# A change to a kernel

A Trainium2 kernel in Tile. Each change is traced through the code before it is run; then its result is given, and at the end why.

## The inputs

From the reference program:

~~~python
kernel_name = 'mk_conv_seq_d4_conv_nhwc64_106bd7'
~~~

The reference program's inputs, by name, type and shape:

~~~text
x: float32 [4, 64, 64, 64]
L0_conv_Wq: float32 [64, 64]
L0_conv_bq: float32 [64]
L0_conv_Wk: float32 [64, 64]
L0_conv_bk: float32 [64]
L0_conv_Wv: float32 [64, 64]
L0_conv_bv: float32 [64]
L0_conv_gamma: float32 [1]
L1_conv_ln1_g: float32 [64]
L1_conv_ln1_b: float32 [64]
L1_conv_pw1_w: float32 [64, 256]
L1_conv_pw1_b: float32 [256]
L1_conv_dw_w: float32 [3, 3, 1, 256]
L1_conv_dw_b: float32 [256]
L1_conv_sca_w: float32 [128, 128]
L1_conv_sca_b: float32 [128]
L1_conv_pw2_w: float32 [128, 64]
L1_conv_pw2_b: float32 [64]
L1_conv_beta: float32 [1, 1, 1, 64]
L1_conv_ln2_g: float32 [64]
L1_conv_ln2_b: float32 [64]
L1_conv_pw3_w: float32 [64, 256]
L1_conv_pw3_b: float32 [256]
L1_conv_pw4_w: float32 [128, 64]
L1_conv_pw4_b: float32 [64]
L1_conv_gamma: float32 [1, 1, 1, 64]
L3_conv_g_W: float32 [64, 32]
L3_conv_g_b: float32 [32]
L3_conv_phi_W: float32 [64, 32]
L3_conv_phi_b: float32 [32]
L3_conv_theta_W: float32 [64, 32]
L3_conv_theta_b: float32 [32]
L3_conv_w_W: float32 [32, 64]
L3_conv_w_b: float32 [64]
L3_conv_gamma: float32 [64]
L3_conv_beta: float32 [64]
~~~

## The kernel

This version passes the check below. Parts that the changes do not touch are left out, as marked.

~~~python
from contextlib import ExitStack
import concourse.bass as bass
import concourse.tile as tile
from concourse import mybir
from concourse.masks import make_identity
from concourse._compat import with_exitstack
F32 = mybir.dt.float32
AF = mybir.ActivationFunctionType
ALU = mybir.AluOpType
AX = mybir.AxisListType
PSUM = bass.MemoryType.PSUM
@with_exitstack
def general_path(ctx: ExitStack, tc: tile.TileContext, a: dict, out: bass.AP):
    nc = tc.nc
    B, H, W, C = a["x"].shape
    N = H * W
    assert (B, H, W, C) == (4, 64, 64, 64)
    EPS1, EPS3 = 1e-6, 1e-3
    const = ctx.enter_context(tc.tile_pool(name="const", bufs=1))
    keep = ctx.enter_context(tc.tile_pool(name="keep", bufs=1))
    big = ctx.enter_context(tc.tile_pool(name="big", bufs=3))
    xp = ctx.enter_context(tc.tile_pool(name="xp", bufs=3))
    wk = ctx.enter_context(tc.tile_pool(name="wk", bufs=8))
    vp = ctx.enter_context(tc.tile_pool(name="vp", bufs=1))
    sm = ctx.enter_context(tc.tile_pool(name="sm", bufs=3))
    pp = ctx.enter_context(tc.tile_pool(name="pp", bufs=2, space=PSUM))
    pa = ctx.enter_context(tc.tile_pool(name="pa", bufs=2, space=PSUM))
    def new_ps():
        return pp.tile([128, 1024], F32, tag="ps", name="ps")
    def new_acc():
        return pa.tile([128, 1024], F32, tag="acc", name="acc")
    def new_wk():
        return wk.tile([128, 1024], F32, tag="wk", name="wk")
    def new_big():
        return big.tile([128, 66 * 66], F32, tag="big", name="big")
    def new_x():
        return xp.tile([128, 32 * 65], F32, tag="x", name="x")[:, 0:2048]
    def new_xp():
        t = xp.tile([128, 32 * 65], F32, tag="x", name="x")
        return t.rearrange("p (w h) -> p w h", h=65)
# ... lines 41 to 43 left out
    xr = keep.tile([128, 2, N], F32, name="xr")
    wy = keep.tile([128, 2, W, C], F32, name="wy")
# ... lines 46 to 50 left out
    ident = const.tile([128, 128], F32, name="ident")
    make_identity(nc, ident)
    jmat = const.tile([128, 128], F32, name="jmat")
# ... lines 54 to 56 left out
    cmat = const.tile([128, 128], F32, name="cmat")
    nc.vector.tensor_sub(cmat, ident, jmat)
    bnmat = const.tile([128, 128], F32, name="bnmat")
    nc.gpsimd.memset(bnmat, 1.0 / (B * N))
    ones = const.tile([128, 64], F32, name="ones")
    nc.gpsimd.memset(ones, 1.0)
    eps1 = const.tile([128, 1], F32, name="eps1")
    nc.gpsimd.memset(eps1, EPS1)
    eps3 = const.tile([128, 1], F32, name="eps3")
# ... lines 66 to 83 left out
    rows = const.tile([n_rows, 128], F32, name="rows")
# ... lines 85 to 97 left out
    vec = const.tile([128, n_rows], F32, name="vec")
# ... lines 99 to 104 left out
    def V(nm, i=0, lo=0, hi=128):
        k = col[nm] + i
        return vec[lo:hi, k : k + 1]
    gam0 = const.tile([128, 1], F32, name="gam0")
# ... lines 109 to 111 left out
    def bcast_rows(nm):
        n = a[nm].shape[0]
        t = const.tile([128, n], F32, name="bc_" + nm)
        nc.gpsimd.dma_start(
            out=t, in_=a[nm].rearrange("(o n) -> o n", o=1).to_broadcast([128, n])
        )
        return t
# ... lines 119 to 123 left out
    def load2(nm):
        n = a[nm].shape[1]
        t = const.tile([128, n], F32, name="w_" + nm)
        for d in range(2):
            nc.gpsimd.dma_start(out=t[64 * d : 64 * d + 64, :], in_=a[nm])
        return t
# ... lines 130 to 133 left out
    def doubled(nm):
        n = a[nm].shape[1]
        t = const.tile([128, 2, 64], F32, name="d_" + nm)
        if n < 64:
            nc.gpsimd.memset(t, 0.0)
        for d in range(2):
            for e in range(2):
                nc.gpsimd.dma_start(out=t[64 * d : 64 * d + 64, e, 0:n], in_=a[nm])
        return t.rearrange("p e n -> p (e n)")
# ... lines 143 to 146 left out
    sca = const.tile([128, 128], F32, name="sca")
    nc.gpsimd.dma_start(out=sca, in_=a["L1_conv_sca_w"])
    pw2 = const.tile([128, C], F32, name="pw2")
    nc.gpsimd.dma_start(out=pw2, in_=a["L1_conv_pw2_w"])
    pw4 = const.tile([128, C], F32, name="pw4")
    nc.gpsimd.dma_start(out=pw4, in_=a["L1_conv_pw4_w"])
    www = const.tile([128, 65], F32, name="www")
# ... lines 154 to 157 left out
    diag = const.tile([128, 9, 128], F32, name="diag")
    for k in range(9):
        nc.vector.tensor_scalar_mul(diag[:, k, :], ident, V("L1_conv_dw_w", 2 * k))
    pwb = const.tile([128, 2, 2], F32, name="pwb")
# ... lines 162 to 168 left out
    resb = const.tile([128, 2], F32, name="resb")
# ... lines 170 to 172 left out
        xs = [new_x(), new_x()]
# ... lines 174 to 184 left out
    def tok(x, s, j):
        if len(x.shape) == 3:
            return x[64 * s : 64 * s + 64, bass.ts(j, 8), 0:64]
        return x[64 * s : 64 * s + 64, bass.ts(j, 512)]
    def layer0(x):
# ... lines 190 to 198 left out
        v = vp.tile([128, 32, C], F32, tag="v", name="v")
# ... lines 200 to 215 left out
        before = None
        for t in range(33):
            now = None
            if t < 32:
                e = [new_wk() for _ in range(4)]
                nmx = sm.tile([128, 4], F32, tag="nmx", name="nmx")
                sums = sm.tile([128, 4], F32, tag="sums", name="sums")
                vq = sm.tile([128, 4, C], F32, tag="vq", name="vq")
# ... lines 224 to 248 left out
            if now:
                nm = sm.tile([128, 1], F32, tag="nm", name="nm")
                nc.vector.tensor_reduce(nm, nmx, AX.X, ALU.min)
                wr = sm.tile([128, 4], F32, tag="wr", name="wr")
                act(wr, nmx, AF.Exp, bias=nm, scale=-1.0)
                tot = sm.tile([128, 1], F32, tag="tot", name="tot")
                prod = sm.tile([128, 4], F32, tag="prod", name="prod")
                stt(prod, sums, 1.0, wr, ALU.mult, ALU.mult, accum_out=tot)
                rec = sm.tile([128, 1], F32, tag="rec", name="rec")
# ... lines 258 to 265 left out
        for i in range(2):
            xs = x[:, bass.ts(i, 1024)]
            stt(xs, acc[i], gam0, xs, ALU.mult, ALU.add)
    def norm(x, g):
        y = new_xp()
        for j in range(4):
            ps = new_ps()
            xs = x[:, bass.ts(j, 512)]
            mm(ps[:, 0:512], cmat, xs, start=True, stop=True)
            t = new_wk()
            act(t[:, 0:512], ps[:, 0:512], AF.Square)
            mm(ps[:, 512:1024], jmat, t[:, 0:512], start=True, stop=True)
            act(t[:, 512:1024], ps[:, 512:1024], AF.Sqrt, bias=eps1)
            nc.vector.reciprocal(t[:, 0:512], t[:, 512:1024])
            stt(
                y[:, bass.ts(j, 8), 0:64],
                ps[:, 0:512].rearrange("p (w h) -> p w h", h=H),
                g,
                t[:, 0:512].rearrange("p (w h) -> p w h", h=H),
                ALU.mult,
                ALU.mult,
            )
        return y
    def layer1(x):
# ... lines 290 to 316 left out
        ysum = sm.tile([128, 4], F32, tag="ysum", name="ysum")
# ... lines 318 to 347 left out
        ytot = sm.tile([128, 1], F32, tag="ytot", name="ytot")
# ... lines 349 to 351 left out
        ch = sm.tile([128, 1], F32, tag="ch", name="ch")
        nc.vector.tensor_scalar(ch, ps[:, 0:1], 1.0 / N, V("L1_conv_sca_b"), ALU.mult, ALU.add)
        pw2s = sm.tile([128, C], F32, tag="pw2s", name="pw2s")
# ... lines 355 to 397 left out
    def neg_max(nmr, lhs, rhs, chunks):
        mx = sm.tile([128, 8, 4], F32, tag="mx", name="mx")
# ... lines 400 to 405 left out
        nm = sm.tile([128, 8], F32, tag="nm8", name="nm8")
# ... lines 407 to 410 left out
    def layer2(x, b):
# ... lines 412 to 421 left out
        def maxima(ib):
            nmr = sm.tile([8, 128], F32, tag="nmr", name="nmr")
            neg_max(
                nmr,
                lambda r, ic: ko[0:64, bass.ts(ic, 128)],
                lambda r, jc: ko[0:64, bass.ts(jc, 512)],
                range(8 * ib, 8 * ib + 8),
            )
            nc.sync.dma_start(
                out=qm[64:65, bass.ts(ib, 1024)].rearrange("o (t n) -> o t n", t=8), in_=nmr
            )
# ... lines 433 to 480 left out
    def layer3(b):
# ... lines 482 to 502 left out
        gx = vp.tile([128, 32, 33], F32, tag="gx", name="gx")
# ... lines 504 to 519 left out
        def maxima(nb):
            nmr = sm.tile([8, 128], F32, tag="nmr", name="nmr")
# ... lines 522 to 534 left out
        for nb in range(4):
# ... lines 536 to 570 left out
            for r in range(2):
# ... lines 572 to 576 left out
                rec = sm.tile([128, 8], F32, tag="rec8", name="rec8")[p0 : p0 + 64, :]
# ... lines 578 to 584 left out
    xs = None
# ... lines 586 to 592 left out
    def channel_mean(src):
        ps = new_ps()
        for bp in range(2):
            part = sm.tile([128, C], F32, tag="part", name="part")
            nc.vector.tensor_reduce(part, src(bp).rearrange("p w c -> p c w"), AX.X, ALU.add)
            mm(ps[:, 0:C], bnmat, part, start=bp == 0, stop=bp == 1)
        return ps[:, 0:C]
    mean = const.tile([128, C], F32, name="mean")
    nc.vector.tensor_copy(mean, channel_mean(lambda bp: wy[:, bp]))
    def squares(bp):
        nc.vector.tensor_sub(wy[:, bp], wy[:, bp], mean.unsqueeze(1).to_broadcast([128, W, C]))
        t = new_big()[:, 0:N].rearrange("p (w c) -> p w c", c=C)
        act(t, wy[:, bp], AF.Square)
        return t
    scale = const.tile([128, C], F32, name="scale")
# ... lines 608 to 621 left out
LO, HI = 1e-26, 1e26
@with_exitstack
def fast_path(ctx: ExitStack, tc: tile.TileContext, a: dict, out: bass.AP, bad):
    nc = tc.nc
    B, H, W, C = a["x"].shape
    N = H * W
    assert (B, H, W, C) == (4, 64, 64, 64)
    EPS1, EPS3 = 1e-6, 1e-3
    const = ctx.enter_context(tc.tile_pool(name="const", bufs=1))
    keep = ctx.enter_context(tc.tile_pool(name="keep", bufs=1))
    big = ctx.enter_context(tc.tile_pool(name="big", bufs=5))
    ep = ctx.enter_context(tc.tile_pool(name="ep", bufs=6))
    tp = ctx.enter_context(tc.tile_pool(name="tp", bufs=2))
    xn = ctx.enter_context(tc.tile_pool(name="xn", bufs=1))
    sm = ctx.enter_context(tc.tile_pool(name="sm", bufs=2))
    pp = ctx.enter_context(tc.tile_pool(name="pp", bufs=1, space=PSUM))
    PW = 65
    PS = pp.tile([128, 4096], F32, name="PS")
    turn_of = {"slots": [0, 1, 2, 3], "ps": 0, "acc": 0, "banks": 0, "bank": 0}
    def new_bank():
        if not turn_of["banks"]:
            turn_of["ps"] += 1
            return 2 * turn_of["slots"][(turn_of["ps"] - 1) % len(turn_of["slots"])]
        turn_of["bank"] += 1
        return (turn_of["bank"] - 1) % turn_of["banks"]
    def take_banks(n):
        turn_of["banks"], turn_of["bank"] = n, 0
    def new_ps():
        if turn_of["banks"]:
            if turn_of["bank"] % turn_of["banks"] == turn_of["banks"] - 1:
                turn_of["bank"] += 1
            k = new_bank(), new_bank()
            return PS[:, 512 * k[0] : 512 * k[0] + 1024]
        s = turn_of["slots"][turn_of["ps"] % len(turn_of["slots"])]
        turn_of["ps"] += 1
        return PS[:, bass.ts(s, 1024)]
    def piece():
        if turn_of["banks"]:
            return PS[:, bass.ts(new_bank(), 512)]
        return new_ps()[:, 0:512]
    def take_slots(*slots):
        turn_of["slots"], turn_of["ps"], turn_of["banks"] = list(slots), 0, 0
    def new_acc():
        turn_of["acc"] += 1
        return PS[:, bass.ts(6 + turn_of["acc"] % 2, 512)]
    def new_e(name="e"):
        return ep.tile([128, 2048], F32, tag="e", name=name)
    def new_t(name="t"):
        return tp.tile([128, 1024], F32, tag="t", name=name)
    def new_big(name):
        return big.tile([128, 4096], F32, tag="big", name=name)
    def new_pad(name="pad"):
        return big.tile([128, 66 * PW + 2], F32, tag="pad", name=name, bufs=1)
# ... lines 675 to 677 left out
    X = keep.tile([128, B, 2048], F32, name="X")
# ... lines 679 to 681 left out
    def fetch_x(b, queues):
        if b % 2 == 0:
            fetch_x.both = new_big("xr")
        t = fetch_x.both[:, bass.ts(b % 2, 2048)].rearrange("p (q n) -> p q n", n=128)
        src = a["x"][b].rearrange(by_rows, p=2, q=16)
        for lo, hi in parts[b > 0]:
            for p in range(2):
                queues[p].dma_start(out=t[64 * p : 64 * p + 64, lo:hi], in_=src[p, :, lo:hi])
        rows_x.append(t)
    busy = new_t("busy")[:, 0:128]
    nc.vector.memset(busy, 0.0)
    def keep_busy(n):
        for _ in range(n):
            mm(PS[:, 2560:2688], busy, busy, start=True, stop=True)
    keep_busy(4)
    qk = const.tile([64, 128], F32, name="qk")
    nc.scalar.dma_start(out=qk[:, 0:64], in_=a["L0_conv_Wq"])
    nc.sync.dma_start(out=qk[:, 64:128], in_=a["L0_conv_Wk"])
    bq = const.tile([64, 1], F32, name="bq")
    nc.gpsimd.dma_start(out=bq, in_=a["L0_conv_bq"].rearrange("(n o) -> n o", o=1))
    fetch_x(0, (nc.sync, nc.scalar))
    gam0 = const.tile([128, 1], F32, name="gam0")
# ... lines 704 to 706 left out
    ident = const.tile([128, 128], F32, name="ident")
    make_identity(nc, ident)
    def blocks(nm, weight, n_out, places, width):
        t = const.tile([128, width], F32, name=nm)
        nc.gpsimd.memset(t, 0.0)
        for s, o in places:
            nc.gpsimd.dma_start(out=t[64 * s : 64 * s + 64, o : o + n_out], in_=a[weight])
        return t
    wv = blocks("wv", "L0_conv_Wv", 64, [(0, 0), (1, 64)], 128)
    def bcast_rows(nm):
        n = a[nm].shape[0]
        t = const.tile([128, n], F32, name="bc_" + nm)
        nc.gpsimd.dma_start(
            out=t, in_=a[nm].rearrange("(o n) -> o n", o=1).to_broadcast([128, n])
        )
        return t
# ... lines 723 to 751 left out
    vec = const.tile([128, n_rows], F32, name="vec")
    for b in range(1, B):
        fetch_x(b, (nc.sync, nc.sync))
    def V(nm, i=0, lo=0, hi=128):
        k = col[nm] + i
        return vec[lo:hi, k : k + 1]
    gb = bcast_rows("L3_conv_g_b")
    pw1 = blocks("pw1", "L1_conv_pw1_w", 256, [(0, 0), (1, 0)], 256)
    sca = const.tile([128, 128], F32, name="sca")
    nc.gpsimd.dma_start(out=sca, in_=a["L1_conv_sca_w"])
    pw2 = const.tile([128, C], F32, name="pw2")
    nc.gpsimd.dma_start(out=pw2, in_=a["L1_conv_pw2_w"])
    pw3 = blocks("pw3", "L1_conv_pw3_w", 256, [(0, 0), (1, 0)], 256)
    pw4 = const.tile([128, C], F32, name="pw4")
# ... lines 766 to 769 left out
    wo = const.tile([128, C], F32, name="wo")
    for k in range(4):
        nc.gpsimd.dma_start(out=wo[32 * k : 32 * k + 32, :], in_=a["L3_conv_w_W"])
    wq = const.tile([128, 128], F32, name="wq")
    bqk = const.tile([128, 1], F32, name="bqk")
    cmat = const.tile([128, 128], F32, name="cmat")
    nc.gpsimd.memset(cmat, 0.0)
    jsel = const.tile([128, 32], F32, name="jsel")
# ... lines 778 to 781 left out
    eps1 = const.tile([128, 1], F32, name="eps1")
    nc.gpsimd.memset(eps1, EPS1)
    eps3 = const.tile([128, 1], F32, name="eps3")
    nc.gpsimd.memset(eps3, EPS3)
    ones = const.tile([128, 64], F32, name="ones")
    nc.gpsimd.memset(ones, 1.0)
    half = const.tile([128, 256], F32, name="half")
    sel4 = const.tile([128, 32], F32, name="sel4")
    pwb = const.tile([128, 2, 2], F32, name="pwb")
    resb = const.tile([128, 2], F32, name="resb")
# ... lines 792 to 852 left out
    sums0 = const.tile([128, B, 32], F32, name="sums0")
    sums2 = const.tile([128, B, 32], F32, name="sums2")
    inv3 = const.tile([128, 2 * B + 1], F32, name="inv3")
    bst = const.tile([128, B, 2, 2, 6], F32, name="bst")
    good, counted = const.tile([128, 4], F32, name="good"), [0]
    cnt = const.tile([1, 1], F32, name="cnt")
    def inside(i, v, lo, hi):
        n = v.shape[1]
        counted[0] += 128 * n
        t = sm.tile([128, 128], F32, tag="inside", name="inside", bufs=1)
        nc.vector.tensor_scalar(t[:, 0:n], v, lo, None, ALU.is_ge)
        nc.vector.scalar_tensor_tensor(
            t[:, 0:n], v, hi, t[:, 0:n], ALU.is_le, ALU.mult, accum_out=good[:, i : i + 1]
        )
    def load_x(b):
        for lo, hi in ((0, 8), (8, 16)) if b else parts[0]:
            ps, n = new_ps(), 128 * (hi - lo)
            for i in range(lo, hi):
                nc.tensor.transpose(ps[:, bass.ts(i - lo, 128)], rows_x[b][:, i, :], ident)
            cut = 0 if b and lo == 8 else n // 2 if lo == 8 else n
            for copy, c0, c1 in ((nc.scalar.copy, 0, cut), (nc.vector.tensor_copy, cut, n)):
                if c0 < c1:
                    copy(X[:, b, 128 * lo + c0 : 128 * lo + c1], ps[:, c0:c1])
            yield 3.0
    def tok(x, s, j):
        return x[64 * s : 64 * s + 64, bass.ts(j, 512)]
    items, due = [], {}
    def at(i, fn):
        due.setdefault(i, []).append(fn)
    class Lane:
        def __init__(self):
            self.now, self.next, self.gens = 0.0, 0.0, []
        def add(self, *gens):
            if not self.gens:
                self.next = self.now
            self.gens += gens
        def step(self):
            try:
                self.next = max(self.next, self.now - 8.0) + next(self.gens[0])
            except StopIteration:
                self.gens.pop(0)
        def tick(self, us):
            self.now += us
            while self.gens and self.next <= self.now:
                self.step()
        def drain(self):
            while self.gens:
                self.step()
# ... lines 901 to 904 left out
    def project0(b):
# ... lines 906 to 909 left out
        for j, w in once if b else ((0, "q"), (0, "v"), (1, "q"), (2, "q"), (1, "v"), (3, "q")):
# ... lines 911 to 939 left out
            else:
                for i in range(8):
                    mm(ps[:, bass.ts(i, 128)], x[:, bass.ts(8 * j + i, 128)], wv, start=True, stop=True)
                for s in range(2):
# ... lines 944 to 947 left out
                    )
            yield 3.7 if b else 3.4
    between, late, steps, LAG = [], [], [], 6
    finished = mybir.DependencyInfo(mybir.DependencyClass.Sync, mybir.DependencyReason.DATA)
    def wait_for(ins, other):
        tc.add_manual_dep(ins, other.name, finished, reason="row halves on one bank")
    def follow(lag=LAG):
        if len(late) > lag:
            late.pop(0)()
    def layer0(b):
        x, m = X[:, b], im[b]
        tiles = {}
# ... lines 960 to 974 left out
        def scale(t):
            _, vq, zs = tiles[t]
            tot = sums0[:, b, t : t + 1]
            nc.vector.tensor_reduce(tot, zs, AX.X, ALU.add)
            rec = sm.tile([128, 1], F32, tag="rec", name="rec")
            nc.vector.reciprocal(rec, tot)
            nc.vector.tensor_scalar_mul(vq, m.v[:, t, :], rec)
        def product(t, i):
# ... lines 983 to 998 left out
            if t == 31 and i >= 2:
                for j in (i, i - 2) if b == B - 1 else (i - 2, i):
                    xs = x[:, bass.ts(j, 512)]
                    stt(xs, PS[:, 2048 + 512 * j : 2560 + 512 * j], gam0, xs, ALU.mult, ALU.add)
                if b == B - 1 and i == 3:
                    take_slots(0, 1, 2)
        def item(t):
            tiles[t] = (
                [new_e() for _ in range(2)], sm.tile([128, C], F32, tag="vq", name="vq", bufs=4),
                sm.tile([128, 4], F32, tag="zs", name="zs", bufs=4),
            )
            for g in range(4):
                if g == 2 and between:
                    between.pop()()
                score(t, g)
                late.append(lambda g=g: product(t, g))
                conv.tick(2.5)
                misc.tick(1.8)
                if g == 0 and t:
                    scale(t - 1)
                follow()
            if t == 31:
                scale(t)
        for t in range(32):
            items.append((lambda t=t: item(t), 0.0))
    def norm(x, y, first, more):
        sq = [new_t("sq"), new_t("sq")]
        for i in range(2):
            act(sq[i], x[:, bass.ts(i, 1024)], AF.Square)
            yield first - 2.5 if i else 2.5
        ps = new_ps()
        for i, src in enumerate(((x, x), (sq[0], sq[1]))):
            for j in range(4):
                c = 512 * j if i == 0 else 512 * (j % 2)
                mm(
                    ps[32 * j : 32 * j + 32, bass.ts(i, 512)], jsel, src[j // 2][:, c : c + 512],
                    start=True, stop=True,
                )
        t = new_t()
        act(t[:, 0:512], ps[:, 0:512], AF.Square)
        stt(t[:, 0:512], t[:, 0:512], -1.0, ps[:, 512:1024], ALU.mult, ALU.add)
        yield 4.0
        act(t[:, 0:512], t[:, 0:512], AF.Ln, bias=eps1)
        act(t[:, 512:1024], t[:, 0:512], AF.Exp, scale=-0.5)
        yield 3.0
        for j in range(4):
            for h in range(2):
                nc.sync.dma_start(
                    out=y[64 * h : 64 * h + 64, bass.ts(j, 512)],
                    in_=t[32 * j + 16 * h : 32 * j + 16 * h + 16, 512:1024]
                    .unsqueeze(1).to_broadcast([16, 4, 512]),
                )
        yield 11.0 + more
        for jp in range(2):
            cols = bass.ts(jp, 1024)
            nc.vector.tensor_mul(y[:, cols], y[:, cols], x[:, cols])
            yield 1.8
    pad = new_pad()
    nc.gpsimd.memset(pad[:, 0:PW], 0.0)
    nc.gpsimd.memset(pad[:, 65 * PW : 66 * PW + 2], 0.0)
    nc.gpsimd.memset(pad[:, PW : 65 * PW].rearrange("p (w h) -> p w h", h=PW)[:, :, 0:1], 0.0)
    def layer1(b):
        x = X[:, b]
        def pointwise(ps, w, r, src, j):
            for o in range(0, 128, 64):
                for s in range(2):
                    mm(
                        ps[o : o + 64, bass.ts(s, 512)],
                        w[64 * s : 64 * s + 64, 128 * r + o : 128 * r + o + 64],
                        tok(src, s, j), start=True, stop=True,
                    )
        y = xn.tile([128, 2048], F32, tag="xn", name="xn")
        yield from norm(x, y, 5.5 if b == B - 1 else 4.5, 3.0 if b == B - 1 else 0.0)
        yg = new_big("yg")
        yw = yg.rearrange("c (s q p h) -> c p q s h", s=2, p=2, h=H)
        ysum = sm.tile([128, 8], F32, tag="ysum", name="ysum")
        for r in (1, 0):
            inner = pad[:, PW + 1 : 65 * PW + 1].rearrange("c (p q s h) -> c q p s h", p=2, s=2, h=PW)
            for j in range(4):
                ps = new_ps()
                pointwise(ps, pw1, r, y, j)
                for s in range(2):
# ... lines 1081 to 1084 left out
                    )
                yield 3.0
            for j in range(4):
                w0 = 16 * j
                y1 = new_t("y1").rearrange("p (w h) -> p w h", h=H)
                for k in range(9):
# ... lines 1091 to 1095 left out
                    elif k == 0:
                        nc.vector.tensor_scalar(y1, win, wt, V("L1_conv_dw_b", r), ALU.mult, ALU.add)
                    elif k < 8 or not r:
                        stt(y1, win, wt, y1, ALU.mult, ALU.add)
                    else:
                        for s in range(2):
# ... lines 1102 to 1104 left out
                            )
                    yield 2.2 if b == B - 1 else 2.05
                if not r:
                    for s in range(2):
                        y2 = yw[:, j // 2, bass.ts(j % 2, 8), s, :]
# ... lines 1110 to 1112 left out
                        )
                    yield 1.8
        ytot = sm.tile([128, 1], F32, tag="ytot", name="ytot")
        nc.vector.tensor_reduce(ytot, ysum, AX.X, ALU.add)
        yield 17.5 if b == B - 1 else 7.0
        ps = new_ps()
        mm(ps[:, 0:1], sca, ytot, start=True, stop=True)
        ch = sm.tile([128, 1], F32, tag="ch", name="ch")
        nc.vector.tensor_scalar(ch, ps[:, 0:1], 1.0 / N, V("L1_conv_sca_b"), ALU.mult, ALU.add)
        pw2s = sm.tile([128, C], F32, tag="pw2s", name="pw2s", bufs=1)
        nc.vector.tensor_scalar_mul(pw2s, pw2, ch)
        yield 8.0 if b == B - 1 else 5.0
        for j in range(4):
            ps = new_ps()
# ... lines 1127 to 1132 left out
            act(t[:, 0:512], ps[:, 0:512], AF.Identity, bias=resb[:, 0:1], scale=V("L1_conv_beta"))
            xs = x[:, bass.ts(j, 512)]
            nc.vector.tensor_add(xs, xs, t[:, 0:512])
            yield 3.0
        z = xn.tile([128, 2048], F32, tag="xn", name="xn")
        far = 1.2 if b == B - 1 else 1.0
        for us in norm(x, z, 6.5, 13.0 if b == B - 1 else 0.0):
            yield far * us
        for j in range(4):
            t, u = new_t(), new_t("u")
            for r in range(2):
# ... lines 1144 to 1147 left out
                else:
                    stt(u, ps, pwb[:, 1, 1:2], t, ALU.add, ALU.mult)
                yield (6.0 if r else 4.0) * far
            ps = new_ps()
            for s in range(2):
                mm(ps[64 * s : 64 * s + 64, 0:512], pw4, u[:, bass.ts(s, 512)], start=True, stop=True)
            act(t[:, 0:512], ps[:, 0:512], AF.Identity, bias=resb[:, 1:2], scale=V("L1_conv_gamma"))
            xs = x[:, bass.ts(j, 512)]
            nc.vector.tensor_add(xs, xs, t[:, 0:512])
            yield 3.0
    def features2(b):
        x = X[:, b]
        im[b].ko = ko = new_big("ko")
        kv = ko[:, 0:N].rearrange("p (a e n) -> p a e n", e=2, n=128)
        for g in range(4):
            ps = piece()
            for i in range(4):
                nc.tensor.transpose(ps[:, bass.ts(i, 128)], x[:, bass.ts(4 * g + i, 128)], ident)
            for e, copy in enumerate((nc.vector.tensor_copy, nc.scalar.copy)):
                own, other = slice(64 * e, 64 * e + 64), slice(64 - 64 * e, 128 - 64 * e)
                copy(kv[own, bass.ts(g, 4), e, :], ps[own, :].rearrange("p (a n) -> p a n", n=128))
                nc.sync.dma_start(out=kv[other, bass.ts(g, 4), e, :], in_=kv[own, bass.ts(g, 4), e, :])
            yield 3.7
    SIDES = [[(7, (h + 1) % 7), ((h + 2) % 7, (h + 3) % 7)] for h in range(7)]
    FULL = [(7, [7])] + [(h, [h] + SIDES[h]) for h in range(6)] + [(6, SIDES[6] + [6])]
    PART = [
        (0, [0, 7, (1, 2), 5, (3, 4), 6]), (1, [1, 2, (5, 6), 3, 4, 7]), (2, [2, 1, 3, 4, 7]),
        (3, [3, 1, 2, 4, 7]), (4, [4, 1, 2, 3, 7]), (7, [7, 0, 1, 2, 3, 4]),
        (6, [6, (2, 3), 0, (4, 7), 5]), (5, [5, (2, 3), (4, 7), 0, 6]),
    ]
    def layer2(b, when_free=None):
        x, m, first = X[:, b], im[b], len(items)
        xw = x.rearrange("p (w h) -> p w h", h=H)
        quads = ((0, 0), (1, 0), (0, 1), (1, 1))
        steps, runs = [], []
        for h, parts_of in PART if b == 0 else FULL:
            for part in parts_of:
                if isinstance(part, int):
                    steps += [(h, part, u, None, None) for u in range(2)]
                else:
                    steps += [(h, g, u, len(runs), 2 * gi + u) for gi, g in enumerate(part) for u in range(2)]
                    runs.append((h, part, len(steps) - 1))
        mine = {h: [n for n, step in enumerate(steps) if step[0] == h] for h in range(8)}
        mine_t = {h: [n for n in mine[h] if steps[n][3] is not None] for h in range(8)}
        m.count = [len([1 for step in steps if step[1:3] == (g, 0)]) for g in range(8)]
        m.first = [4 * sum(m.count[:g]) for g in range(8)]
        m.mirrored = [h for h, _ in (PART if b == 0 else FULL) if mine_t[h]]
        begin = [mine[h][0] for h in range(8)]
        spread_at = {mine_t[h][-1] + (5 if b else 9): h for h in m.mirrored}
        late_start = 4 if b else 6
        slow = range(runs[2][2] - 3, runs[2][2] + 4)
        used, todo, seen = {}, [], set()
        st = {"e": {}, "T": {}, "esum": {}}
        def tile_of(run):
            return run % 2
        def slot(g, t):
            k = used[g, t] = used.get((g, t), -1) + 1
            c = m.first[g] + m.count[g] * t + k
            return m.zs[:, c : c + 1]
        def weights(h):
            if "xr" not in st:
                st["xr"] = (
                    new_e("xr") if b == 0 else new_pad("xr") if b == 1
                    else xn.tile([128, 2048], F32, tag="xn", name="xn")
# ... lines 1212 to 1223 left out
        def score(n):
            h, g, u, _, _ = steps[n]
            if n == 0:
                if b > 1:
                    take_slots(0, 1, 2)
                m.zs = sm.tile([128, 216], F32, tag="zs2", name="zs2")
# ... lines 1230 to 1245 left out
        def turned(n):
            _, _, _, run, ti = steps[n]
            if run is None:
                return
            k = tile_of(run)
            if k not in st["T"]:
                st["T"][k] = new_big("turned")
            T = st["T"][k].rearrange("p (e s j) -> p s e j", e=16, s=8)
            nc.vector.transpose(
                T[:, 2 * ti : 2 * ti + 2], st["e"][n].rearrange("p (s e i) -> p s e i", s=2, e=16)
            )
        def column_sums(n):
# ... lines 1258 to 1262 left out
            if k == (0 if moved else 1):
                st["esum"][h] = new_e("esum")
            if h not in st["esum"]:
                return
            esum = st["esum"][h][:, 0:1024]
            if moved:
                both = st["esum"][h]
                nc.gpsimd.dma_start(
                    out=both[:, bass.ts(k % 2, 1024)], in_=e, **({} if k < 2 else {"accum_op": ALU.add})
                )
                if n == mine_t[h][-1]:
                    nc.gpsimd.dma_start(out=esum, in_=both[:, 1024:2048], accum_op=ALU.add)
            else:
                nc.gpsimd.tensor_add(esum, st["e"][mine_t[h][0]] if k == 1 else esum, e)
            if n == mine_t[h][-1]:
                nc.gpsimd.tensor_add(esum[:, 0:512], esum[:, 0:512], esum[:, 512:1024])
        def spread_sums(h):
            if h == m.mirrored[0]:
                m.cs = sm.tile([128, 128], F32, tag="cs2", name="cs2", bufs=1)
                if b == 0:
                    nc.gpsimd.memset(m.cs, 0.0)
            esum = st["esum"][h]
            nc.vector.transpose(esum[:, 512:1024], esum[:, 0:512])
            nc.vector.tensor_reduce(
                m.cs[:, bass.ts(h, 16)], esum[:, 512:1024].rearrange("p (e j) -> p e j", j=32), AX.X, ALU.add
            )
        def products(n):
# ... lines 1290 to 1298 left out
            if n == mine[h][-1]:
                got, cols = list(st["acc"]), m.A[:, bass.ts(h, 512)]
                fresh = h not in seen
                if fresh:
                    seen.add(h)
                    nc.scalar.copy(cols, got.pop(0))
                if b == 0:
                    own, k = new_e("own"), 512 * len(got)
                    nc.scalar.copy(own[:, 0:k], got[0] if fresh else PS[:, 3072:4096])
                    got = [own[:, 0:512], own[:, 512:1024]][: len(got)]
                for acc in got:
                    nc.vector.tensor_add(cols, acc, cols)
        def turned_products(run):
            h, pair, _ = runs[run]
            T, slots = st["T"][tile_of(run)], [new_ps(), new_ps()]
            for e in range(16):
                c = e % 2
                w = 1024 * (h % 2) + 256 * (e % 4) + 64 * (e // 4)
                for q in range(4):
                    rows_ = slice(32 * q, 32 * q + 32)
                    o = 512 * (q % 2)
                    mm(
                        slots[q // 2][64 * c : 64 * c + 64, o : o + 256], st["xr"][rows_, w : w + 64],
                        T[rows_, bass.ts(e, 256)], start=e < 2, stop=e >= 14,
                    )
            view = m.A.rearrange("p (g t q j) -> p g q t j", g=8, t=4, q=4)
            for i in range(2):
                for gi, g in enumerate(pair):
                    cols = view[:, g, 2 * i : 2 * i + 2]
                    part = (
                        slots[i].rearrange("p (q m) -> p q m", q=2)[:, :, 128 * gi : 128 * gi + 128]
                        .rearrange("p q (t j) -> p q t j", j=32)
                    )
                    if g in seen:
                        nc.vector.tensor_add(cols, part, cols)
                    else:
                        nc.vector.tensor_copy(cols, part)
            seen.update(pair)
        def item(n):
            if n in weights_at:
                weights(weights_at[n])
            score(n)
            turned(n)
            column_sums(n)
            todo.append(n)
            if n == 2:
                m.A = new_big("A")
            if b == 0:
                for _ in range(2 if n < 3 else 1):
                    follow(0)
                if n == 2:
                    assert not late
                conv.tick(1.5 if n in slow else 3.3)
                misc.tick(1.8)
            if n >= late_start:
                for _ in range(2):
                    if todo and todo[0] <= n - (3 if b == 0 and todo[0] in begin else 2):
                        products(todo.pop(0))
            for run, (_, _, last) in enumerate(runs):
                if n - (3 if b == 0 or run == 0 else 2) == last:
                    turned_products(run)
                    st["runs"] = st.get("runs", 0) + 1
                    if run == len(runs) - 2 and when_free:
                        when_free()
            if n == len(steps) - 1:
                while todo:
                    products(todo.pop(0))
                assert st["runs"] == len(runs)
            if n in spread_at:
                spread_sums(spread_at[n])
        for n in range(len(steps)):
            items.append((lambda n=n: item(n), 1.6 if b else 0.0))
        for n, h in spread_at.items():
            if n >= len(steps):
                at(len(items) + (1 if b else 5), lambda h=h: spread_sums(h))
    def close2(b):
        x, m = X[:, b], im[b]
        ps, tot, n = piece(), sums2[:, b, :], 4 * max(m.mirrored) + 4
        cs = m.cs.rearrange("p (j k) -> p j k", k=4)
        for k in range(4):
            mm(ps[32 * k : 32 * k + 32, 0:n], sel4, cs[:, 0:n, k], start=True, stop=True)
        g = 0
        while g < 8:
            k = g
            while k < 8 and m.count[k] == m.count[g]:
                k += 1
            nc.vector.tensor_reduce(
                tot[:, 4 * g : 4 * k],
                m.zs[:, m.first[g] : m.first[g] + 4 * m.count[g] * (k - g)]
                .rearrange("p (t k) -> p t k", k=m.count[g]), AX.X, ALU.add,
            )
            g = k
        nc.vector.tensor_add(tot[:, 0:n], ps[:, 0:n], tot[:, 0:n])
        rz = sm.tile([128, 32], F32, tag="rz2", name="rz2")
        nc.vector.reciprocal(rz, tot)
        yield
        for i in range(4):
            ps = new_ps()
            for j in range(8):
                c = 1024 * i + 128 * j
                nc.tensor.transpose(ps[:, bass.ts(j, 128)], m.A[:, c : c + 128], ident)
            blocks_ = ps.rearrange("p (j n) -> p j n", n=128)
            nc.vector.tensor_mul(
                blocks_, blocks_, rz[:, bass.ts(i, 8)].unsqueeze(2).to_broadcast([128, 8, 128])
            )
            xs = x[:, bass.ts(i, 512)].rearrange("p (j h) -> p j h", h=H)
            for o in range(2):
                nc.vector.tensor_add(xs, ps.rearrange("p (j o h) -> p j o h", j=8, o=2)[:, :, o, :], xs)
            yield
    wys, early = {}, []
    BY_DMA = (2, 5, 8, 11, 14, 17, 20, 23, 26)
    MORE_BY_DMA = (2, 4, 7, 9, 12, 14, 17, 19, 22, 24)
    small, between3 = {}, {}
    held = []
    def open3(b):
        x, m = X[:, b], im[b]
        m.tg = new_big("tg")
        m.th = m.tg[:, 0:1024]
        m.gx = m.tg[:, 1024:2048].rearrange("p (t d) -> p t d", d=32)
        for nb in range(2):
            ps = piece()
            for jj in range(2):
                for s in range(2):
                    k = 2 * s + jj
                    mm(
                        ps[32 * k : 32 * k + 32, :], thw[64 * s : 64 * s + 64, :],
                        tok(x, s, 2 * nb + jj), start=True, stop=True,
                    )
            nc.vector.tensor_scalar_add(m.th[:, bass.ts(nb, 512)], ps, V("L3_conv_theta_b"))
            yield 3.0
        m.own = own = m.tg[:, 2048:3072].rearrange("p (s n) -> p s n", s=2)
        for s in range(2):
            ps = piece()
            for j in range(4):
                mm(
                    ps[32 * j : 32 * j + 32, :], phw[64 * s : 64 * s + 64, :],
                    tok(x, s, j), start=True, stop=True,
                )
            nc.vector.tensor_scalar_add(own[:, s, :], ps, V("L3_conv_phi_b"))
            yield 3.0
        for i in range(2):
            ps = piece()
            for t in range(8):
                mm(ps[:, bass.ts(t, 64)], x[:, bass.ts(8 * i + t, 128)], gw, start=True, stop=True)
            for s in range(2):
                nc.vector.tensor_add(
                    m.gx[:, 16 * s + 8 * i : 16 * s + 8 * i + 8, :],
                    ps.rearrange("p (t s d) -> p t s d", s=2, d=32)[:, :, s, :],
                    gb.unsqueeze(1).to_broadcast([128, 8, 32]),
                )
            yield 3.0
    def keys3(b):
        m = im[b]
        m.ph = new_big("ph")
        keys = m.ph.rearrange("p (s n) -> p s n", s=2)
        for j in range(4):
            for k in range(4):
                nc.sync.dma_start(
                    out=keys[32 * k : 32 * k + 32, :, bass.ts(j, 512)],
                    in_=m.own[32 * j : 32 * j + 32, :, :],
                )
    def layer3(b):
        m, first, last = im[b], len(items), b == B - 1
        es, st = {}, {}
        def scores(n):
# ... lines 1464 to 1480 left out
            def exp(lo, hi):
                while lo < hi:
                    k = lo + 1
                    while k < hi and banks[k] == banks[k - 1] + 1:
                        k += 1
                    act(
                        e[:, 512 * lo : 512 * k],
                        PS[:, 512 * banks[lo] : 512 * banks[lo] + 512 * (k - lo)], AF.Exp,
                    )
                    lo = k
# ... lines 1491 to 1498 left out
            if mc in by_dma:
                if mc == by_dma[0]:
                    st["dma"] = xn.tile([128, 2048], F32, tag="xn", name="xn")
# ... lines 1502 to 1509 left out
        def products(n):
# ... lines 1511 to 1514 left out
            if last and n >= 62:
                st["z"] = PS[:, 3072:3584]
                for k in range(4):
                    mm(
                        st["z"][32 * k : 32 * k + 32, :], ones[:, 0:32], e[:, bass.ts(k, 512)],
                        start=n == 62, stop=False,
                    )
            elif mc == 1:
                nc.vector.tensor_add(esum, es[n - 1], e)
            elif mc and mc not in by_dma:
                nc.vector.tensor_add(esum, esum, e)
            if mc == by_dma[-1] + 4:
# ... lines 1527 to 1529 left out
            if last and n == 63:
                sums(st["z"], False)
            for i in (n - 1, n) if last and n == 63 else (n,):
                for k in range(4):
# ... lines 1534 to 1536 left out
                    )
            if mc == 31 and not (last and n == 63):
                st["yz"] = new_t("yz")
                nc.scalar.copy(st["yz"][:, 0:512], st["y"])
                if held:
                    held.pop()()
        def sums(z, alone):
            for k in range(4):
                mm(
                    z[32 * k : 32 * k + 32, :], ones[:, 0:32],
                    m.tg[:, 2048 + 512 * k : 2560 + 512 * k], start=alone, stop=True,
                )
        def log(cols):
            st["inv"] = st.get("inv") or new_t("inv")
            act(st["inv"][:, cols], st["yz"][:, 512 + cols.start : 512 + cols.stop], AF.Ln)
        def exp(cols):
            act(st["inv"][:, cols], st["inv"][:, cols], AF.Exp, scale=-1.0)
        def newton(nb):
            yz, t = st["yz"], st.pop("inv")
            r, d = t[:, 0:512], t[:, 512:1024]
            nc.vector.tensor_mul(d, yz[:, 512:1024], r)
            stt(d, d, -2.0, r, ALU.add, ALU.mult, accum_out=inv3[:, 2 * b + nb : 2 * b + nb + 1])
            stt(yz[:, 0:512], d, -1.0, yz[:, 0:512], ALU.mult, ALU.mult)
        def totals(n):
# ... lines 1561 to 1563 left out
            steps = [
                lambda: log(slice(0, 256)), lambda: log(slice(256, 512)),
                lambda: exp(slice(0, 256)), lambda: exp(slice(256, 512)), lambda: newton(n // 32),
            ]
            for i, fn in enumerate(steps):
                if n == 63 and b < 2:
                    fn()
                else:
                    small.setdefault(first + n + 5 + min(i, 3), []).append(fn)
        def project(yz, ps, c0, cols):
            for k in range(4):
                s, jj = k // 2, k % 2
                mm(
                    ps[64 * s : 64 * s + 64, 512 * jj : 512 * jj + c0], wo[32 * k : 32 * k + 32, :],
                    yz[32 * k : 32 * k + 32, cols], start=True, stop=True,
                )
        def close(nb):
            if b % 2 == 0 and nb == 0:
                wys["pair"] = new_big("wy") if b else new_pad("wy")
            if nb == 0:
                wys[b] = wys["pair"][:, bass.ts(b % 2, 2048)]
            ps = new_ps()
            project(st["yz"], ps, 512, slice(0, 512))
            wy = wys[b][:, bass.ts(nb, 1024)]
            act(wy, ps, AF.Identity, bias=V("L3_conv_w_b"))
            for i in range(2):
                nc.vector.bn_stats(bst[:, b, nb, i, :], wy[:, bass.ts(i, 512)])
# ... lines 1591 to 1615 left out
        for n in range(64):
            items.append((lambda n=n: scores(n), 1.0))
            at(first + n + 2, lambda n=n: products(n))
            if last and n == 63:
                at(first + n + 2, close_last)
            elif n % 32 == 31:
                ends = [(5 if n == 63 and b < 2 else 4, lambda n=n: totals(n))]
                ends += [(11, lambda n=n: close(n // 32))]
                for i, fn in ends:
                    if n == 63 and b < 2:
                        at(first + n + i, fn)
                    else:
                        between3[first + n + i] = 2 if i < 11 else 3, fn
    conv_from, misc_from, misc_to = {}, {}, {}
    for b in range(B):
        if b:
            misc_to[len(items)] = True
        layer0(b)
        if b + 1 < B:
            gens = [load_x(i) for i in range(1, B)] if b == 0 else []
            misc_from[32 * b + 16] = gens + [project0(b + 1)]
        conv_from[32 * b + 34] = layer1(b)
    misc_from[112] = [features2(0)]
    for b in range(B):
        misc_to[len(items)] = True
        f = len(items)
        if b == 0:
            layer2(b)
            misc_from[f + 88] = [features2(b + 1)]
        else:
            layer2(b, lambda b=b: keys3(b - 1))
            turns = close2(b - 1)
            for i in (9 if b == 1 else 8, 11, 21, 31, 41):
                at(f + i, lambda turns=turns: next(turns))
            misc_from[f + 46] = [open3(b - 1)]
            f = len(items)
            misc_to[f] = True
            layer3(b - 1)
            if b + 1 < B:
                turns = features2(b + 1)
                for i in (4, 7, 10, 13):
                    between3[f + i] = 2, lambda turns=turns: next(turns)
    f = len(items)
    ends = [close2(B - 1)] * 5 + [open3(B - 1)] * 6
    for i, gen in enumerate(ends):
        between3[f - 58 + 2 * i] = 3 if 0 < i < 5 else 2, lambda gen=gen: next(gen)
    at(f - 39, lambda: keys3(B - 1))
    misc_to[f] = True
    layer3(B - 1)
    def run():
        nc.scalar.preload_act_table_set("natural_log_exp_and_others")
        fold, loads, first = fold_qk(), load_x(0), project0(0)
        next(fold)
        next(loads)
        next(fold)
        next(first)
        next(loads)
        between.append(lambda: next(loads))
        misc.add(first)
        conv_from[3] = setup()
        for i in range(max(max(due) + 1, len(items))):
            if i in misc_to:
                misc.drain()
            if i in misc_from:
                misc.add(*misc_from[i])
            if i in conv_from:
                conv.add(conv_from[i])
            us = 1.0
            if i < len(items):
                fn, us = items[i]
                fn()
            conv.tick(us)
            misc.tick(us)
            for fn in due.get(i, []):
                fn()
            conv.tick(us)
            misc.tick(us)
    def begin_out(i, upto=8):
        b, g = i // 2, i % 2
        if i == 0:
            take_slots(0, 1, 2)
        ps = new_ps()
        if i == 0:
            take_slots(1, 2)
        elif i == 2:
            take_slots(0, 1, 2)
        go_on_out(i, ps, 0, upto)
        return ps
    def go_on_out(i, ps, lo, hi):
        b, g = i // 2, i % 2
        for k in range(lo, hi):
            mm(
                ps[:, bass.ts(k, 128)],
                X[:, b, 1024 * g + 128 * k : 1024 * g + 128 * k + 128], ident,
                start=k % 4 == 0, stop=False,
            )
    def finish():
        early.append(begin_out(1))
        mv = sm.tile([128, 2], F32, tag="mv", name="mv")
# ... lines 1715 to 1722 left out
        mean = sm.tile([128, 4], F32, tag="mean", name="mean")
        nc.vector.tensor_copy(mean[:, 0:3], acc[:, 0:3])
        stt(mean[:, 3:4], mean[:, 2:3], mean[:, 2:3], mean[:, 1:2], ALU.mult, ALU.add)
        rstd = sm.tile([128, 1], F32, tag="rstd", name="rstd")
        act(rstd, mean[:, 3:4], AF.Ln, bias=eps3)
        act(rstd, rstd, AF.Exp, scale=-0.5)
        mg = sm.tile([128, 1], F32, tag="mg", name="mg")
        stt(mg, mean[:, 0:1], -1.0, V("L3_conv_gamma"), ALU.mult, ALU.mult)
        scale = sm.tile([128, 1], F32, tag="scale", name="scale")
        nc.vector.tensor_mul(scale, rstd, V("L3_conv_gamma"))
        shift = sm.tile([128, 1], F32, tag="shift", name="shift")
# ... lines 1734 to 1738 left out
        def part(i):
            return X[:, i // 2, bass.ts(i % 2, 1024)], wys[i // 2][:, bass.ts(i % 2, 1024)]
        def end_out(i, lo=0, hi=8):
            for k in range(lo, hi):
                mm(
                    early[i][:, bass.ts(k, 128)], part(i)[1][:, bass.ts(k, 128)], dscale,
                    start=False, stop=k % 4 == 3,
                )
        def store(i, o, half_=None):
            dst = out[i // 2].rearrange(by_rows, p=2, q=16)[:, :, bass.ts(i % 2, 8)]
            if i < E:
                for p, queue in enumerate((nc.sync, nc.scalar if i < E - 1 else nc.sync)):
                    queue.dma_start(
                        out=dst[p].rearrange("h q n -> h (q n)"), in_=o[64 * p : 64 * p + 64, 0:1024]
# ... lines 1753 to 1762 left out
        def add_shift(i):
            o = new_e("o")
            if i == 0:
                nc.vector.tensor_copy(shifts, acc2[:, 0:128])
            nc.vector.tensor_add(
                o[:, 0:1024].rearrange("p (k n) -> p k n", n=128),
                early[i].rearrange("p (k n) -> p k n", n=128),
                shifts.unsqueeze(1).to_broadcast([128, 8, 128]),
            )
            store(i, o)
        def by_p(x):
            return x.rearrange("c (q p h) -> c q p h", p=2, h=H)
        E, os, pss = len(early), {}, {}
        def add(i):
            if i == 2 * B - 2:
                os["last"] = new_big("o")
            os[i] = new_e("o") if i < 2 * B - 2 else os["last"][:, bass.ts(i % 2, 2048)]
            xs, ws = part(i)
            nc.vector.tensor_add(
                os[i][:, 1024:2048].rearrange("c (q h p) -> c q p h", p=2, h=H), by_p(xs), by_p(ws)
            )
        def turn_out(i):
            pss[i] = new_ps()
            for k in range(8):
                nc.tensor.transpose(
                    pss[i][:, bass.ts(k, 128)], os[i][:, 1024 + 128 * k : 1152 + 128 * k], ident
                )
# ... lines 1790 to 1821 left out
def conv_seq_kernel(ctx: ExitStack, tc: tile.TileContext, a: dict, out: bass.AP):
    nc = tc.nc
    flag = ctx.enter_context(tc.tile_pool(name="flag", bufs=1))
    bad = flag.tile([1, 1], mybir.dt.int32, name="bad")
    fast_path(tc, a, out, bad)
    n_bad = nc.values_load(bad[0:1, 0:1], min_val=0, max_val=1 << 20)
    with tc.If(n_bad > 0):
        general_path(tc, a, out)
_INS = [
# ... lines 1831 to 1837 left out
_OUTS = [((4, 64, 64, 64), "float32")]
def kernel(**inputs):
# ... lines 1840 to 1846 left out
    for name in _INS:
        v = _np.ascontiguousarray(inputs[name])
        arrays[f"in_{name}_dram"] = v
        args[name] = nc.dram_tensor(
            f"in_{name}_dram", v.shape, _mybir.dt.from_np(v.dtype), kind="ExternalInput"
        ).ap()
    outs = [
        nc.dram_tensor(f"out_{i}_dram", shape, _mybir.dt.from_np(_np.dtype(dtype)), kind="ExternalOutput").ap()
# ... lines 1855 to 1861 left out
~~~

## The check

Each version is built for the chip and then run in the instruction-level simulator with its race detector on. The run must end, and the outputs must be finite and agree with the reference within bounds. A version can fail by a data race, a semaphore race, a deadlock, NaN or inf, wrong values, a read of memory that it has not written, or a refusal by the build. The simulator fills memory that was never written with NaN and refuses most reads of bytes that still belong to an earlier tile. Tile gives a tile its slot at its first write; tiles of one tag take their slots in the order in which the code first writes them, while other ready work may be reordered; a deadlock over slots is found when the kernel is built.

## Change 1, to the kernel above

~~~diff
--- before.py
+++ after.py
@@ -1171,9 +1171,9 @@
     SIDES = [[(7, (h + 1) % 7), ((h + 2) % 7, (h + 3) % 7)] for h in range(7)]
     FULL = [(7, [7])] + [(h, [h] + SIDES[h]) for h in range(6)] + [(6, SIDES[6] + [6])]
     PART = [
-        (0, [0, 7, (1, 2), 5, (3, 4), 6]), (1, [1, 2, (5, 6), 3, 4, 7]), (2, [2, 1, 3, 4, 7]),
-        (3, [3, 1, 2, 4, 7]), (4, [4, 1, 2, 3, 7]), (7, [7, 0, 1, 2, 3, 4]),
-        (6, [6, (2, 3), 0, (4, 7), 5]), (5, [5, (2, 3), (4, 7), 0, 6]),
+        (0, [0, 5, (1, 2), (3, 4), (6, 7)]), (1, [1, 2, (5, 6), 3, 4, 7]), (2, [2, 1, 3, 4, 7]),
+        (3, [3, 1, 2, 4, 7]), (4, [4, 1, 2, 3, 7]), (7, [7, 1, 2, 3, 4]),
+        (6, [6, 5, (2, 3), (4, 7)]), (5, [5, (2, 3), (4, 7), 0, 6]),
     ]
     def layer2(b, when_free=None):
         x, m, first = X[:, b], im[b], len(items)
@@ -1195,7 +1195,7 @@
         begin = [mine[h][0] for h in range(8)]
         spread_at = {mine_t[h][-1] + (5 if b else 9): h for h in m.mirrored}
         late_start = 4 if b else 6
-        slow = range(runs[2][2] - 3, runs[2][2] + 4)
+        slow = range(runs[3 if b == 0 else 2][2] - 6, runs[3 if b == 0 else 2][2] + 7)
         used, todo, seen = {}, [], set()
         st = {"e": {}, "T": {}, "esum": {}}
         def tile_of(run):
@@ -1306,6 +1306,8 @@
                     own, k = new_e("own"), 512 * len(got)
                     nc.scalar.copy(own[:, 0:k], got[0] if fresh else PS[:, 3072:4096])
                     got = [own[:, 0:512], own[:, 512:1024]][: len(got)]
+                    while h in (1, 2, 3, 4, 7) and got:
+                        nc.gpsimd.dma_start(out=cols, in_=got.pop(0), accum_op=ALU.add)
                 for acc in got:
                     nc.vector.tensor_add(cols, acc, cols)
         def turned_products(run):
@@ -1641,7 +1643,7 @@
         f = len(items)
         if b == 0:
             layer2(b)
-            misc_from[f + 88] = [features2(b + 1)]
+            misc_from[f + 84] = [features2(b + 1)]
         else:
             layer2(b, lambda b=b: keys3(b - 1))
             turns = close2(b - 1)
~~~

### Trace

1. Hunks in order.
   - PART: rows 0, 7 and 6 change, which affects `steps`, `runs`, `m.count`, `spread_at` and the `T` tiles.
   - `slow`: the window of 1.5 us conv ticks is re-indexed and widened.
   - `products`: for h in 1, 2, 3, 4, 7, `own` is added into `m.A` by accumulating gpsimd DMAs.
   - `misc_from[f + 88]` becomes `f + 84`, so `features2(1)` starts earlier and takes a `big` tile for `ko`.

2. PART coverage. Is every ordered block still counted once? Row 0 takes 0, 5 and 1, 2, 3, 4, 6, 7 directly; the last six are also turned, for the other rows. Row 7 has 7, 1, 2, 3, 4, plus 0, 6, 5 by turning. Row 6 has 6, 5, 2, 3, 4, 7, plus 0 and 1. Each reaches eight.
   Counts by g are 2, 6, 8, 8, 8, 4, 4, 8, sum 48, so `m.zs` needs 192 of 216 columns. Row sums plus column sums also give eight per g (g=0: 2 + 6; g=5: 4 + 4).

3. Step numbers: h0 0-15, h1 16-29, h2 30-39, h3 40-49, h4 50-59, h7 60-69, h6 70-81, h5 82-95, so 96 steps instead of 100. Runs end at 7, 11, 15, 23, 77, 81, 87, 91.
   Could a T tile be overwritten early? `turned_products` comes at last + 3: 10, 14, 18, 26, 80, 84, 90, 94. Runs 2, 3, 6 and 7 first write at 12, 20, 84 and 88, each after the run two before was consumed (10, 14, 80, 84). The assert on eight runs holds.

4. Accumulating DMA. Run 2 at n=18 makes 6 and 7 seen; 1 to 4 are seen by 14. So for 1, 2, 3, 4, 7 `fresh` is false and `cols` already holds data. `own` is f32 in SBUF and the queue is gpsimd. The Trainium skill says an accumulate must wait for an earlier DMA to the same bytes; both write `cols`, a tracked overlap, so Tile places that wait. The emptied `got` skips the vector adds.

5. Spread. Keys 24, 32, 90 and 100 do not collide; 100 goes to `at(len(items) + 5)`, f+101, before `close2(0)` at f+105. The longer life of h6's `esum` does not raise the step 85 peak, by the printed lines. The lines that fill `e` in `score` are left out.

6. Does `features2(1)` at f+84 find a `big` slot? `bufs=5`. Live then: `ko` of image 0 (scores go on to 95), T0 and T1 (runs 6 and 7), `m.A`, and `yg` of `layer1(3)` if its reads are not over. That fills all five, so `ko` of image 1 needs the slot of `yg`.

7. When is `yg` last read? `layer1(3)` joins conv at 130, n=2 (f=128). Its yields: norm 2.5+3+4+3+14+1.8+1.8 = 30.1; r=1 gives 12 + 36*2.2 = 91.2; r=0 gives 98.4; then 17.5 and 8.0. The pw2 pieces therefore start at 245.2, 248.2, 251.2, 254.2. The matmul lines there are left out, but `yg` has no other consumer and the loop follows `pw2s`.

8. Lane time after item n is 3.3(n-1) minus 1.8 per slow item.
   - Before: slow 20..26, 7 items, 12.6 less; j=3 is emitted at n=82, well ahead of 88.
   - After: runs[3][2] = 23, slow 17..29, 13 items, 23.4 less. At n=84 the lane stands at 250.5, at n=85 at 253.8, at n=86 at 257.1. So j=1 falls at 84, j=2 at 85, j=3 at 86.

   `features2(1)` is added at 84 and its first step runs in that item's `misc.tick(1.8)`. Its copies into `ko` thus precede two readers of `yg` in the code.

9. Can reordering escape? `take_slots(0, 1, 2)` at the end of layer0(3) leaves three PSUM slots. With `features2` on slot s, run 5's `turned_products` in item 84 takes s+1 and s+2. If `score` takes one slot, score(85) takes s, j=2 s+1, score(86) s+2, and j=3 s.
   Then j=3 waits for the exp of score(85), that score for the `features2` copies out of s, those copies for the `big` slot, and the slot for j=3's read of `yg`. The cycle lies in data and slots, not only queue order.

10. Weighing: coverage, T reuse and the accumulates close. The earlier `features2(1)` combined with the wider slow window puts the sixth `big` tile before the last reads of `yg`, with a PSUM rotation closing the loop. The forecast is a slot deadlock found at the build; left-out lines in `score` and the pw2 loop are the remaining doubt.

Verdict before the run: it deadlocks (chance of passing: 22 in 100).

### Result

The version deadlocked.

~~~text
DeadlockException: Deadlock detected!
Tile ko_9110 (needed by I-9115, InstTensorCopy from kernel.py::1168) is waiting for a slot of tag 'big' of pool 'big' (bufs=5); all of that tag's slots are held by A_7570, ko_6561, turned_7603, turned_7675, yg_7809.
If the tiles on a line above must be live at the same time, raise bufs= for their tag or give some of them another tag.
  line 1859, in kernel: with _tile.TileContext(nc) as tc:
~~~

## Trying a fix

Steps 6 to 8 found it: `ko_9110` is `ko` of `features2(1)`, opened at `f + 84`, and `yg_7809` fills the fifth `big` slot until piece j=3 at n=86. One repair is to open `ko` after that; `f + 88` does, keeping the widened `slow`.

~~~diff
--- before.py
+++ after.py
@@ -1644,5 +1644,5 @@
         if b == 0:
             layer2(b)
-            misc_from[f + 84] = [features2(b + 1)]
+            misc_from[f + 88] = [features2(b + 1)]
         else:
             layer2(b, lambda b=b: keys3(b - 1))
~~~

The last `pw2s` piece is emitted at n=86, two items before `ko`, so `yg` no longer depends on work written after `ko`. The four steps of `features2(1)` fall at n=88, 90, 92 and 94, inside the 96 items. A fault hidden so far could lie in the accumulating DMAs or the `e` slots near step 85, whose allocation is partly left out; the remaining doubt is moderate. Chance of passing: 83 in 100.

The patched version passed the check.

The pass confirms the later start, and with it the accumulating DMAs and the `e` slots as the check sees them; no chip ran it. The patch cures the fault for the check. It gives up the earlier start of `features2(1)`, one line of the change, and keeps the wider `slow`. Narrowing `slow` back to 7 items at `f + 84` would by count serve too, but was not run.

## Why change 1 failed

The rule is that a tag has `bufs` slots, here 5, and that its tiles are first written in code order, so a sixth needs an earlier tile's last reader to be able to run first. It comes from the code and the check's description. Before the change the last pw2 piece fell at n=83, ahead of the request at n=88. What kept the scheduler from running the late pieces first is not in the printed lines.

On a chip. The build stops while the instructions are being ordered, so no program exists and nothing reaches a chip.

The trace in hindsight. Steps 6 to 8 decided it: the live tiles and the late pw2 pieces were found before the run.

Step 8 is false in "j=1 falls at 84". By the printed yields `layer1(2)` needs 309.0 but has had 306.6 when `layer1(3)` joins, so the latter starts 2.4 late. At n=84 its clock reads 250.5 - 2.4 = 248.1, short of 248.2, so j=1 falls at 85. "Precede two readers" should be three, and "j=3 is emitted at n=82" should be 83. The direction is unchanged, and j=3 still falls at 86.

Step 9 was a guess resting on the left-out `score`. With one slot per score, j=1 and j=2 both fall in item 85 and j=3 lands on s+1, not s, so the stated cycle does not follow, nor does step 10's "with a PSUM rotation closing the loop". The deadlock shows only that reordering did not escape.

The patched version's pass bears out step 4's accumulating DMAs. For step 5 it shows that the six `e` slots suffice, not that the peak at step 85 is no higher. Step 5 is false in "The longer life of h6's `esum`": h6's first turned step is 74 before and after the change, and its spread moves from 92 to 90, so that life is shorter. What grows is its overlap with h5's, whose first turned step moves from 88 to 84.

To carry over. When a change moves a tile's first write or the last reader of an earlier tile of its tag, here by slowing one generator lane and starting another earlier, recount both clocks, including time carried over from the lane's previous generator, and check that the last reader of the tile whose slot is needed is still emitted before the new tile's first write, or that nothing it waits for depends on that write.
